# A change to a kernel

A Trainium2 kernel in raw Bass. Each change is traced through the code before it is run; then its result is given, and at the end why.

## The inputs

The reference program's inputs, by name, type and shape:

~~~text
dense_ctx: float32 [2048, 16]
ids: int32 [2048, 39]
tbl_0: float32 [1000, 16]
tbl_1: float32 [125000, 16]
tbl_2: float32 [1250, 16]
tbl_3: float32 [12500, 16]
tbl_4: float32 [125000, 16]
tbl_5: float32 [1000, 16]
tbl_6: float32 [1000, 16]
tbl_7: float32 [125000, 16]
tbl_8: float32 [1250, 16]
tbl_9: float32 [1250, 16]
tbl_10: float32 [125000, 16]
tbl_11: float32 [125000, 16]
tbl_12: float32 [1000, 16]
tbl_13: float32 [12500, 16]
tbl_14: float32 [1250, 16]
tbl_15: float32 [12500, 16]
tbl_16: float32 [1000, 16]
tbl_17: float32 [1000, 16]
tbl_18: float32 [125000, 16]
tbl_19: float32 [1000, 16]
tbl_20: float32 [125000, 16]
tbl_21: float32 [1250, 16]
tbl_22: float32 [12500, 16]
tbl_23: float32 [1250, 16]
tbl_24: float32 [125000, 16]
tbl_25: float32 [1000, 16]
tbl_26: float32 [12500, 16]
tbl_27: float32 [12500, 16]
tbl_28: float32 [1000, 16]
tbl_29: float32 [12500, 16]
tbl_30: float32 [12500, 16]
tbl_31: float32 [1000, 16]
tbl_32: float32 [125000, 16]
tbl_33: float32 [125000, 16]
tbl_34: float32 [1000, 16]
tbl_35: float32 [12500, 16]
tbl_36: float32 [12500, 16]
tbl_37: float32 [12500, 16]
tbl_38: float32 [1000, 16]
W_top1: float32 [272, 512]
b_top1: float32 [512]
W_top2: float32 [512, 256]
b_top2: float32 [256]
W_top3: float32 [256, 1]
L0_rec_w0: float32 [39, 39, 128]
L0_rec_w1: float32 [39, 64, 128]
L0_rec_w2: float32 [39, 64, 128]
L0_rec_b0: float32 [128]
L0_rec_b1: float32 [128]
L0_rec_b2: float32 [128]
~~~

## The kernel

This version passes the check below.

~~~python
import numpy as np
import concourse.bass as bass
from concourse import mybir
from concourse.alu_op_type import AluOpType as ALU
from contextlib import ExitStack
BATCH, FIELDS, DIM = 2048, 39, 16
MAPS = 128
HALF = MAPS // 2
ROWS = 128
GROUPS = BATCH // ROWS
CHAN = DIM // 2
COLS = ROWS * CHAN
BANK = 512
CHUNKS = 2 * GROUPS
SHIFTS = FIELDS // 2 + 1
PER0 = 3
N0 = -(-SHIFTS // PER0)
N1 = -(-FIELDS // 2)
TILES = N1 + N0 + N1
LO = 64
SPLIT = LO + FIELDS
TRIPLE = FIELDS * PER0
PERIODIC = N1 * MAPS
BACK = PERIODIC + TRIPLE + PER0 * (N0 - 1)
PICK_W = BACK + TRIPLE
D1, D2, D3, DENSE = 272, 512, 256, 16
PAIRED = range(0, N1)
SQUARED = range(N1, N1 + N0)
LAST = range(N1 + N0, TILES)
PLAN = "FFFFFFFFFFFFFFFFFFFFFFFFFFFFFFFFFFFFFFFFFFFFFFF"
LAG = 3
SUB = 2
NF, NR, NS = 6, 0, 0
OFFSET = 9
def layer_of(j):
    return 1 if j in PAIRED else 0 if j in SQUARED else 2
def rows_of(j):
    if j in SQUARED:
        u = j - N1
        return FIELDS * min(PER0, SHIFTS - PER0 * u)
    t = j if j in PAIRED else j - N1 - N0
    return HALF * min(2, FIELDS - 2 * t)
def rank(j, kinds):
    return sum(PLAN[i] in kinds for i in range(j))
def earlier(j, kinds, ring):
    mine = rank(j, kinds) % ring
    for i in reversed(range(j)):
        if PLAN[i] in kinds and rank(i, kinds) % ring == mine:
            return 0, i
    for i in reversed(range(TILES)):
        if PLAN[i] in kinds and rank(i, kinds) % ring == mine:
            return 1, i
class Turn:
    def __init__(self, loop, plus):
        self.loop, self.plus = loop, plus
        self.fixed, self.odd = loop is None, plus % 2
    def shift(self, n):
        return Turn(self.loop, self.plus + n)
    def number(self):
        return self.plus
    def real(self):
        return not self.fixed or 0 <= self.plus < CHUNKS
    def count(self, per, plus):
        return self.linear(2 * per, per * self.plus + plus)
    def group(self, per, plus):
        return self.linear(per, per * (self.plus // 2) + plus)
    def linear(self, per, plus):
        return plus if self.fixed else self.loop * per + plus
def turns(engine, emit, loops=GROUPS - 1):
    for j in range(TILES):
        emit(Turn(None, -1), j)
    for p in range(2 * TILES + OFFSET):
        emit(Turn(None, p // TILES), p % TILES)
    with engine.Fori(1, loops) as g:
        for p in range(OFFSET, OFFSET + 2 * TILES):
            emit(Turn(g, p // TILES), p % TILES)
    for p in range(2 * loops * TILES + OFFSET, CHUNKS * TILES + OFFSET):
        emit(Turn(None, p // TILES), p % TILES)
def build(nc, a, out):
    f32, f32r, i32 = mybir.dt.float32, mybir.dt.float32r, mybir.dt.int32
    ACT, AX = mybir.ActivationFunctionType, mybir.AxisListType
    SPLITS = "VG"
    plan_f, plan_r = PLAN.count("F"), TILES - PLAN.count("F")
    first_r = sum(PLAN[j] in SPLITS for j in SQUARED)
    ctx = ExitStack()
    with ctx:
        def sb(name, shape, dt=f32):
            return ctx.enter_context(nc.sbuf_tensor(name, shape, dt))
        def ps(name, banks):
            return ctx.enter_context(nc.psum_tensor(name, [128, banks * BANK], f32))
        def sem(name):
            return ctx.enter_context(nc.semaphore(name))
        spread = sb("spread", [128, N1, COLS])
        w_plain = sb("w_plain", [128, max(plan_f, 1), MAPS])
        w_high = sb("w_high", [128, max(plan_r, 1), MAPS], f32r)
        w_low = sb("w_low", [128, max(plan_r, 1), MAPS], f32r)
        pick = sb("pick", [SPLIT, PICK_W], f32r)
        ident = sb("ident", [128, 128])
        bias = sb("bias", [128, 3])
        mark = sb("mark", [128, 2])
        rows_id = sb("rows_id", [ROWS, FIELDS], i32)
        landed = sb("landed", [ROWS, FIELDS, DIM])
        rows_x = sb("rows_x", [ROWS, FIELDS, DIM])
        x_split = sb("x_split", [SPLIT, COLS], f32r)
        x_thrice = sb("x_thrice", [TRIPLE, COLS])
        maps1 = sb("maps1", [128, COLS])
        direct01 = sb("direct01", [128, COLS])
        direct2 = sb("direct2", [128, COLS])
        sums = sb("sums", [128, 2, 2, ROWS])
        feats = sb("feats", [128, 2, BATCH])
        prod_f = sb("prod_f", [128, NF, COLS])
        if plan_r:
            prod_r = sb("prod_r", [128, NR, COLS])
            high = sb("high", [128, NS, COLS], f32r)
            low = sb("low", [128, NS, COLS], f32r)
        zacc = [ps("zacc_a", 2), ps("zacc_b", 2)]
        maps2 = ps("maps2", 2)
        side = [ps("side_a", 1), ps("side_b", 1)]
        s_const = sem("s_const")
        s_wload = sem("s_wload")
        s_zero = sem("s_zero")
        s_prep = sem("s_prep")
        s_fold = sem("s_fold")
        s_ids = sem("s_ids")
        s_mark = sem("s_mark")
        s_gather = sem("s_gather")
        s_rows = sem("s_rows")
        s_side = sem("s_side")
        s_high = sem("s_high")
        s_low = sem("s_low")
        s_thrice = sem("s_thrice")
        s_spread = sem("s_spread")
        s_prod = sem("s_prod")
        s_square = sem("s_square")
        s_round = sem("s_round")
        s_lowv = sem("s_lowv")
        s_lowg = sem("s_lowg")
        s_mm = sem("s_mm")
        s_z0 = sem("s_z0")
        s_z1 = sem("s_z1")
        s_z2 = sem("s_z2")
        s_sum01 = sem("s_sum01")
        s_sum2 = sem("s_sum2")
        s_feat = sem("s_feat")
        s_mlp = sem("s_mlp")
        s_dense = sem("s_dense")
        s_dense_c = sem("s_dense_c")
        s_h = sem("s_h")
        s_hc = sem("s_hc")
        s_out = sem("s_out")
        def n_kind(turn, j, kinds):
            at_start = sum(PLAN[i] in kinds for i in SQUARED)
            if turn.fixed and turn.number() < 0:
                return rank(j, kinds) - rank(N1, kinds)
            if turn.fixed and turn.number() == CHUNKS - 1 and j in LAST:
                return turn.count(rank(TILES, kinds), rank(j, kinds))
            return turn.count(rank(TILES, kinds), at_start + rank(j, kinds))
        def n_tile(turn, j):
            return n_kind(turn, j, "FVG")
        def n_prod(turn, j):
            return turn.count(2 * N1, j if j in PAIRED else j - N0)
        def n_square(turn, j):
            return turn.shift(1).count(2 * N0, 2 * (j - N1))
        def n_side(turn, use):
            return turn.count(SIDES, use)
        TURN_X, THRICE, SQUARE_X, SPREAD_X = 0, 2, 4, 4 + 2 * N0
        SIDES = SPREAD_X + 2 * N1
        def has(turn, j):
            if j in SQUARED:
                return turn.shift(1).real()
            return turn.real()
        def before(turn, j, kinds, ring):
            back, i = earlier(j, kinds, ring)
            then = turn.shift(-back) if back else turn
            if then.fixed and not has(then, i):
                return before(then, i, kinds, ring) if then.number() >= 0 or i in LAST else None
            return then, i
        def slot(j, kinds, ring):
            return rank(j, kinds) % ring
        staged = spread[:, :, :].rearrange("p t c -> p (t c)")
        st0a = staged[:, 0:N0 * MAPS].rearrange("p (t s) -> p t s", s=MAPS)
        st0b = staged[:, N0 * MAPS:2 * N0 * MAPS].rearrange("p (t s) -> p t s", s=MAPS)
        st1 = staged[:, 2 * N0 * MAPS:(2 * N0 + N1) * MAPS].rearrange("p (t s) -> p t s", s=MAPS)
        st2 = staged[:, (2 * N0 + N1) * MAPS:(2 * N0 + 2 * N1) * MAPS].rearrange("p (t s) -> p t s", s=MAPS)
        st_pick = staged[0:SPLIT, 8192:8192 + PICK_W]
        at = [0]
        def mlp(parts, n):
            at[0] += n
            return staged[0:parts, at[0] - n:at[0]]
        m_w1 = mlp(128, 2 * D2).rearrange("p (t n) -> p t n", t=2)
        m_w1d = mlp(DENSE, D2)
        m_w2 = mlp(128, 4 * D3).rearrange("p (t n) -> p t n", t=4)
        m_w3 = mlp(128, 2)
        m_b1 = mlp(128, 4)
        m_b2 = mlp(128, 2)
        m_dense = mlp(128, GROUPS * DENSE).rearrange("p (g e) -> p g e", e=DENSE)
        m_ctx = mlp(DENSE, BATCH)
        m_h1 = mlp(128, 2 * 4 * BANK).rearrange("p (b t n) -> p b t n", b=2, t=4)
        m_h2 = mlp(128, 2 * 2 * BANK).rearrange("p (b t n) -> p b t n", b=2, t=2)
        m_y = mlp(1, BATCH)
        def mlp_bank(n, m):
            k = 7 * n + m
            return zacc[k % 4 // 2][:, k % 2 * BANK:(k % 2 + 1) * BANK]
        w0, w1, w2 = a["L0_rec_w0"], a["L0_rec_w1"], a["L0_rec_w2"]
        FULL = N1 - 1
        block = ctx.enter_context(nc.Block())
        @block.sync
        def _(sp):
            n_w = 0
            sp.dma_start(st_pick, a["pick"]).then_inc(s_const, 16)
            sp.dma_start(ident[:, :], a["ident"]).then_inc(s_const, 16)
            for n, b in enumerate(("L0_rec_b0", "L0_rec_b1", "L0_rec_b2")):
                sp.dma_start(bias[:, n:n + 1], a[b].rearrange("(p o) -> p o", o=1)).then_inc(s_const, 16)
            for w, st in ((w1, st1), (w2, st2)):
                flat = w.rearrange("h k s -> (h k) s")
                sp.dma_start(st[:, 0:FULL, :], flat[0:FULL * 128, :].rearrange("(t p) s -> p t s", p=128)
                             ).then_inc(s_wload, 16)
                sp.dma_start(st[0:HALF, FULL, :], flat[FULL * 128:, :]).then_inc(s_wload, 16)
            flat = w0.rearrange("h k s -> (h k) s")
            sp.wait_ge(s_zero, 1)
            for u, s, lo, hi in W0_RUNS:
                f, g = (lo - s) % FIELDS, (lo + PER0 * u) % FIELDS
                for st, start in ((st0a, f * FIELDS + g), (st0b, g * FIELDS + f)):
                    if st is st0b and u == s == 0:
                        continue
                    stop = start + (hi - lo - 1) * (FIELDS + 1) + 1
                    sp.dma_start(st[s * FIELDS + lo:s * FIELDS + hi, u, :], flat[start:stop:FIELDS + 1, :]
                                 ).then_inc(s_wload, 16)
            ids = a["ids"]
            sp.dma_start(rows_id[:, :], ids[0:ROWS, :]).then_inc(s_ids, 16)
            with sp.Fori(1, GROUPS) as g:
                sp.wait_ge(s_gather, g * (16 * FIELDS))
                sp.dma_start(rows_id[:, :], ids[bass.ds(g * ROWS, ROWS), :]).then_inc(s_ids, 16)
            sp.wait_ge(s_prod, 2 * N1 * CHUNKS)
            wt1, wt2 = a["W_top1"], a["W_top2"]
            loads = [
                (m_w1[0:HALF, 0, :], wt1[HALF:2 * HALF, :]), (m_w1[HALF:128, 0, :], wt1[0:HALF, :]),
                (m_w1[:, 1, :], wt1[MAPS:2 * MAPS, :]), (m_w1d, wt1[2 * MAPS:D1, :]),
                (m_w2, wt2.rearrange("(t p) n -> p t n", p=128)),
                (m_w3, a["W_top3"].rearrange("(t p) o -> p (t o)", p=128)),
                (m_b1, a["b_top1"].rearrange("(t p) -> p t", p=128)),
                (m_b2, a["b_top2"].rearrange("(t p) -> p t", p=128)),
                (m_dense, a["dense_ctx"].rearrange("(g p) e -> p g e", p=128)),
            ]
            assert len(loads) == MLP_LOADS
            for dst, src in loads:
                sp.dma_start(dst, src, allow_slow_non_contiguous=True).then_inc(s_mlp, 16)
            sp.wait_ge(s_hc, 28)
            sp.dma_start(out.rearrange("b o -> o b"), m_y[0:1, :]).then_inc(s_out, 16)
            sp.wait_ge(s_out, 16)
        @block.gpsimd
        def _(pool):
            tables = [a[f"tbl_{f}"] for f in range(FIELDS)]
            nc.gpsimd.memset(mark[:, :], 0.0).then_inc(s_mark, 1)
            def gather(f):
                nc.gpsimd.indirect_dma_start(
                    out=landed[:, f, :], out_offset=None, in_=tables[f],
                    in_offset=bass.IndirectOffsetOnAxis(ap=rows_id[:, f:f + 1], axis=0),
                ).then_inc(s_gather, 16)
            def emit(turn, j):
                if turn.fixed and turn.number() == -1 and j == 0:
                    pool.wait_ge(s_ids, 16)
                    for f in range(FIELDS):
                        gather(f)
                nxt = turn.shift(3 if turn.odd else 2)
                half = FIELDS // 2 + 1
                f = j if turn.odd else half + j
                if nxt.real() and f < (half if turn.odd else FIELDS):
                    if turn.odd and j == 0:
                        pool.wait_ge(s_ids, nxt.group(16, 16))
                        pool.wait_ge(s_rows, nxt.group(1, 0))
                        pool.wait_ge(s_mark, nxt.group(1, 0))
                        nc.gpsimd.tensor_tensor(mark[:, 0:1], mark[:, 0:1], mark[:, 1:2], ALU.add
                                                ).then_inc(s_mark, 1)
                    gather(f)
                if PLAN[j] == "G" and has(turn, j):
                    s = slot(j, SPLITS, NS)
                    p = slot(j, SPLITS, NR)
                    rows = rows_of(j)
                    pool.wait_ge(s_round, n_kind(turn, j, SPLITS) + 1)
                    was = before(turn, j, SPLITS, NS)
                    if was:
                        pool.wait_ge(s_mm, n_tile(*was) + 1)
                    nc.gpsimd.tensor_tensor(low[0:rows, s, :], prod_r[0:rows, p, :], high[0:rows, s, :],
                                            ALU.subtract).then_inc(s_lowg, 1)
            turns(pool, emit, GROUPS - 2)
        @block.scalar
        def _(act):
            def take(turn, layer):
                z = zacc[(turn.odd + {1: 0, 0: 1, 2: 0}[layer]) % 2]
                b = bias[:, layer:layer + 1]
                if layer == 2:
                    act.wait_ge(s_mm, n_tile(turn, TILES - 1) + 1)
                    if not turn.fixed or turn.number() > 0:
                        act.wait_ge(s_sum2, turn.count(1, 0))
                    nc.scalar.activation(direct2[:, :], z[:, :], ACT.Relu, bias=b).then_inc(s_z2, 1)
                    return
                if layer == 0:
                    act.wait_ge(s_mm, n_tile(turn, N1 + N0 - 1) + 1)
                    if turn.real():
                        act.wait_ge(s_prod, turn.count(2 * N1, N1))
                        act.wait_ge(s_sum01, turn.count(1, 1))
                    to, keep, s = maps1, HALF, s_z0
                else:
                    act.wait_ge(s_mm, n_tile(turn, N1 - 1) + 1)
                    if not turn.fixed or turn.number() > 0:
                        act.wait_ge(s_prod, turn.count(2 * N1, 0))
                        act.wait_ge(s_sum01, turn.count(1, 0))
                    to, keep, s = maps2, 0, s_z1
                nc.scalar.activation(to[0:HALF, :], z[0:HALF, :], ACT.Relu, bias=b[0:HALF, :])
                nc.scalar.activation(to[HALF:128, :], z[0:HALF, :], ACT.Relu, bias=b[0:HALF, :])
                nc.scalar.activation(direct01[keep:keep + HALF, :], z[HALF:128, :], ACT.Relu,
                                     bias=b[HALF:128, :]).then_inc(s, 1)
            def spread_tile(turn, t):
                nxt = turn.shift(1)
                rows = rows_of(t)
                for hf in range(2):
                    use = SPREAD_X + 2 * t + hf
                    act.wait_ge(s_side, n_side(nxt, use) + 1)
                    if turn.real() and hf == 0:
                        act.wait_ge(s_prod, n_prod(turn, N1 + N0 + t) + 1)
                    nc.scalar.activation(spread[0:rows, t, hf * BANK:(hf + 1) * BANK],
                                         side[use % 2][0:rows, :], ACT.Copy).then_inc(s_spread, 1)
            def emit(turn, j):
                nxt, last = turn.shift(1), turn.shift(-1)
                if turn.fixed and turn.number() == -1 and j == 0:
                    act.wait_ge(s_gather, 16 * FIELDS)
                    nc.scalar.activation(rows_x[:, :, :], landed[:, :, :], ACT.Copy).then_inc(s_rows, 1)
                    act.wait_ge(s_const, 16 * 5)
                    act.wait_ge(s_prep, 1)
                    act.wait_ge(s_zero, 2)
                if PLAN[j] in SPLITS and has(turn, j):
                    s, p, rows = slot(j, SPLITS, NS), slot(j, SPLITS, NR), rows_of(j)
                    if j in SQUARED:
                        act.wait_ge(s_square, n_square(turn, j) + 2)
                    else:
                        act.wait_ge(s_prod, n_prod(turn, j) + 1)
                    was = before(turn, j, SPLITS, NS)
                    if was:
                        act.wait_ge(s_mm, n_tile(*was) + 1)
                    nc.scalar.activation(high[0:rows, s, :], prod_r[0:rows, p, :], ACT.Copy
                                         ).then_inc(s_round, 1)
                if nxt.real():
                    if j in (1 + LAG, 3 + LAG):
                        hf = (j - 1 - LAG) // 2
                        act.wait_ge(s_side, n_side(nxt, TURN_X + hf) + 1)
                        nc.scalar.activation(x_split[0:FIELDS, hf * BANK:(hf + 1) * BANK],
                                             side[hf][0:FIELDS, :], ACT.Copy).then_inc(s_high, 1)
                    if j in (8 + LAG, 9 + LAG):
                        hf = j - 8 - LAG
                        act.wait_ge(s_side, n_side(nxt, THRICE + hf) + 1)
                        if turn.real():
                            act.wait_ge(s_square, turn.count(2 * N0, 2 * N0))
                        nc.scalar.activation(x_thrice[:, hf * BANK:(hf + 1) * BANK],
                                             side[hf][0:TRIPLE, :], ACT.Copy).then_inc(s_thrice, 1)
                    if j == N1 + N0 - 1 + LAG:
                        take(turn, 0)
                    t = j - N1 - N0 - LAG
                    if 0 <= t:
                        spread_tile(turn, t)
                if j < LAG and turn.real():
                    spread_tile(last, N1 - LAG + j)
                if j == N1 - 1 + LAG and turn.real():
                    take(turn, 1)
                if j == LAG - 1 and last.real():
                    take(last, 2)
                if j == 40 and not turn.odd and turn.shift(2).real():
                    act.wait_ge(s_gather, turn.group(16 * FIELDS, 2 * 16 * FIELDS))
                    act.wait_ge(s_side, n_side(nxt, TURN_X + 1) + 1)
                    nc.scalar.activation(rows_x[:, :, :], landed[:, :, :], ACT.Copy).then_inc(s_rows, 1)
            turns(act, emit)
            act.wait_ge(s_mlp, 16 * MLP_LOADS)
            for n in range(4):
                act.wait_ge(s_dense, n + 1)
                nc.scalar.activation(m_ctx[:, n * BANK:(n + 1) * BANK], side[n % 2][0:DENSE, :], ACT.Copy
                                     ).then_inc(s_dense_c, 1)
            for n in range(4):
                for m in range(7):
                    act.wait_ge(s_h, 7 * n + m + 1)
                    bank = mlp_bank(n, m)
                    if m < 4:
                        nc.scalar.activation(m_h1[:, n % 2, m, :], bank, ACT.Relu, bias=m_b1[:, m:m + 1]
                                             ).then_inc(s_hc, 1)
                    elif m < 6:
                        nc.scalar.activation(m_h2[:, n % 2, m - 4, :], bank, ACT.Relu, bias=m_b2[:, m - 4:m - 3]
                                             ).then_inc(s_hc, 1)
                    else:
                        nc.scalar.activation(m_y[0:1, n * BANK:(n + 1) * BANK], bank[0:1, :], ACT.Copy
                                             ).then_inc(s_hc, 1)
        @block.vector
        def _(dve):
            nc.vector.memset(st0b[:, 0, :], 0.0).then_inc(s_zero, 1)
            nc.vector.memset(x_split[32:64, :].bitcast(f32), 0.0).then_inc(s_zero, 1)
            dve.wait_ge(s_const, 16 * 5)
            nc.vector.tensor_copy(pick[:, :], st_pick)
            dve.wait_ge(s_wload, 16 * N_WLOADS)
            nc.vector.tensor_tensor(st0a[0:TRIPLE, 0:N0 - 1, :], st0a[0:TRIPLE, 0:N0 - 1, :], st0b[0:TRIPLE, 0:N0 - 1, :],
                                    ALU.add)
            tail = rows_of(N1 + N0 - 1)
            nc.vector.tensor_tensor(st0a[0:tail, N0 - 1, :], st0a[0:tail, N0 - 1, :], st0b[0:tail, N0 - 1, :],
                                    ALU.add).then_inc(s_fold, 1)
            dve.wait_ge(s_fold, 1)
            for j in range(TILES):
                rows = rows_of(j)
                src = (st1[0:rows, j, :] if j in PAIRED else st0a[0:rows, j - N1, :] if j in SQUARED
                       else st2[0:rows, j - N1 - N0, :])
                if PLAN[j] == "F":
                    last = nc.vector.tensor_copy(w_plain[0:rows, rank(j, "F"), :], src)
                else:
                    last = nc.vector.tensor_copy(w_high[0:rows, rank(j, SPLITS), :], src)
            last.then_inc(s_fold, 1)
            dve.wait_ge(s_fold, 2)
            for j in range(TILES):
                rows = rows_of(j)
                src = (st1[0:rows, j, :] if j in PAIRED else st0a[0:rows, j - N1, :] if j in SQUARED
                       else st2[0:rows, j - N1 - N0, :])
                if PLAN[j] != "F":
                    r = rank(j, SPLITS)
                    last = nc.vector.tensor_tensor(w_low[0:rows, r, :], src, w_high[0:rows, r, :], ALU.subtract)
            if plan_r:
                last.then_inc(s_fold, 1)
                dve.wait_ge(s_fold, 3)
            nc.vector.memset(sums[:, :, :, :], 0.0).then_inc(s_prep, 1)
            def low_part(turn, j):
                s, p, rows = slot(j, SPLITS, NS), slot(j, SPLITS, NR), rows_of(j)
                dve.wait_ge(s_round, n_kind(turn, j, SPLITS) + 1)
                was = before(turn, j, SPLITS, NS)
                if was:
                    dve.wait_ge(s_mm, n_tile(*was) + 1)
                nc.vector.tensor_tensor(low[0:rows, s, :], prod_r[0:rows, p, :], high[0:rows, s, :],
                                        ALU.subtract).then_inc(s_lowv, 1)
            def product(turn, j):
                rows = rows_of(j)
                if PLAN[j] == "F":
                    to = prod_f[0:rows, slot(j, "F", NF), :]
                    was = before(turn, j, "F", NF)
                    if was:
                        dve.wait_ge(s_mm, n_tile(*was) + 1)
                else:
                    to = prod_r[0:rows, slot(j, SPLITS, NR), :]
                    was = before(turn, j, SPLITS, NR)
                    if was:
                        k = PLAN[was[1]]
                        dve.wait_ge(s_lowv if k == "V" else s_lowg, n_kind(*was, k) + 1)
                if j in SQUARED:
                    u, nxt = j - N1, turn.shift(1)
                    if u == 0:
                        dve.wait_ge(s_thrice, nxt.count(2, 2))
                    for hf in range(2):
                        use = SQUARE_X + 2 * u + hf
                        dve.wait_ge(s_side, n_side(nxt, use) + 1)
                        nc.vector.tensor_tensor(to[:, hf * BANK:(hf + 1) * BANK], side[use % 2][0:rows, :],
                                                x_thrice[0:rows, hf * BANK:(hf + 1) * BANK], ALU.mult
                                                ).then_inc(s_square, 1)
                    return
                t = j if j in PAIRED else j - N1 - N0
                if j in PAIRED:
                    if t == 0:
                        dve.wait_ge(s_z0, turn.count(1, 1))
                    dve.wait_ge(s_spread, turn.count(2 * N1, 2 * t + 2))
                elif t == 0:
                    dve.wait_ge(s_z1, turn.count(1, 1))
                maps = maps1 if j in PAIRED else maps2
                nc.vector.tensor_tensor(to, spread[0:rows, t, :], maps[0:rows, :], ALU.mult).then_inc(s_prod, 1)
            def channel_sum(turn, which):
                src, ready, done = ((direct01, s_z1, s_sum01), (direct2, s_z2, s_sum2))[which]
                dve.wait_ge(ready, turn.count(1, 1))
                if not turn.odd and (not turn.fixed or turn.number() > 0):
                    dve.wait_ge(s_feat, turn.count(1, 0))
                nc.vector.tensor_reduce(sums[:, which, turn.odd, :],
                                        src[:, :].rearrange("p (d b) -> p b d", b=ROWS), AX.X, ALU.add
                                        ).then_inc(done, 1)
            def feature(turn, which):
                dve.wait_ge((s_sum01, s_sum2)[which], turn.count(1, 1))
                nc.vector.tensor_tensor(feats[:, which, bass.ds(turn.group(ROWS, 0), ROWS)],
                                        sums[:, which, 0, :], sums[:, which, 1, :], ALU.add).then_inc(s_feat, 1)
            def emit(turn, j):
                nxt, last = turn.shift(1), turn.shift(-1)
                if has(turn, j):
                    product(turn, j)
                then, i = (turn, j - SUB) if j >= SUB else (last, j - SUB + TILES)
                if PLAN[i] == "V" and has(then, i):
                    low_part(then, i)
                if nxt.real() and j in (7, 8):
                    hf = j - 7
                    dve.wait_ge(s_high, nxt.count(2, hf + 1))
                    nc.vector.tensor_tensor(x_split[LO:SPLIT, hf * BANK:(hf + 1) * BANK], side[hf][0:FIELDS, :],
                                            x_split[0:FIELDS, hf * BANK:(hf + 1) * BANK], ALU.subtract
                                            ).then_inc(s_low, 1)
                if turn.real() and j == N1 + LAG + 2:
                    channel_sum(turn, 0)
                if turn.real() and turn.odd and j == N1 + LAG + 4:
                    feature(turn, 0)
                if last.real() and j == LAG + 2:
                    channel_sum(last, 1)
                if last.real() and last.odd and j == LAG + 4:
                    feature(last, 1)
            turns(dve, emit)
        @block.tensor
        def _(pe):
            def contract(turn, j):
                layer = layer_of(j)
                z = zacc[(turn.odd + {1: 0, 0: 1, 2: 0}[layer]) % 2]
                rows = rows_of(j)
                of = {1: PAIRED, 0: SQUARED, 2: LAST}[layer]
                first, last = j == of[0], j == of[-1]
                if first and layer == 1:
                    pe.wait_ge(s_z0, turn.count(1, 1))
                    if not turn.fixed or turn.number() > 0:
                        pe.wait_ge(s_z1, turn.count(1, 0))
                if first and layer == 0 and turn.real():
                    if not turn.fixed or turn.number() > 0:
                        pe.wait_ge(s_z2, turn.count(1, 0))
                if first and layer == 2:
                    pe.wait_ge(s_z1, turn.count(1, 1))
                def mm(hf, w, x, start, stop):
                    return nc.tensor.matmul(z[:, hf * BANK:(hf + 1) * BANK], w, x[:, hf * BANK:(hf + 1) * BANK],
                                            start=start, stop=stop)
                if PLAN[j] == "F":
                    if j in SQUARED:
                        pe.wait_ge(s_square, n_square(turn, j) + 2)
                    else:
                        pe.wait_ge(s_prod, n_prod(turn, j) + 1)
                    x = prod_f[0:rows, slot(j, "F", NF), :]
                    for hf in range(2):
                        done = mm(hf, w_plain[0:rows, rank(j, "F"), :], x, first, last)
                else:
                    s, r = slot(j, SPLITS, NS), rank(j, SPLITS)
                    wh, wl = w_high[0:rows, r, :], w_low[0:rows, r, :]
                    pe.wait_ge(s_round, n_kind(turn, j, SPLITS) + 1)
                    for hf in range(2):
                        mm(hf, wl, high[0:rows, s, :], first, False)
                    for hf in range(2):
                        mm(hf, wh, high[0:rows, s, :], False, False)
                    k = PLAN[j]
                    pe.wait_ge(s_lowv if k == "V" else s_lowg, n_kind(turn, j, k) + 1)
                    for hf in range(2):
                        done = mm(hf, wh, low[0:rows, s, :], False, last)
                done.then_inc(s_mm, 1)
            def side_work(turn, j):
                nxt = turn.shift(1)
                if not nxt.real():
                    return
                xh = [x_split[:, hf * BANK:(hf + 1) * BANK] for hf in range(2)]
                if j in (1, 3):
                    hf = (j - 1) // 2
                    if hf == 0:
                        pe.wait_ge(s_rows, nxt.group(1, 1))
                    if turn.real():
                        pe.wait_ge(s_spread, turn.count(2 * N1, 2 * N1 - 1 + hf))
                    for d in range(CHAN // 2):
                        done = nc.tensor.matmul(side[hf][0:FIELDS, d * ROWS:(d + 1) * ROWS],
                                                rows_x[:, :, nxt.odd * CHAN + hf * CHAN // 2 + d], ident[:, :],
                                                start=d == 0, stop=d == CHAN // 2 - 1, skip_group_check=True)
                    done.then_inc(s_side, 1)
                if j in (8, 9):
                    hf = j - 8
                    pe.wait_ge(s_low, nxt.count(2, hf + 1))
                    nc.tensor.matmul(side[hf][0:TRIPLE, :],
                                     pick[:, BACK:BACK + TRIPLE], xh[hf],
                                     start=True, stop=True).then_inc(s_side, 1)
                u = j - N1 + 3
                if 0 <= u < N0:
                    sel = pick[:, PERIODIC + PER0 * u:PERIODIC + PER0 * u + TRIPLE]
                    for hf in range(2):
                        if u == 0:
                            pe.wait_ge(s_thrice, nxt.count(2, hf + 1))
                        else:
                            pe.wait_ge(s_square, nxt.count(2 * N0, 2 * u - 1 + hf))
                        nc.tensor.matmul(side[hf][0:TRIPLE, :], sel, xh[hf],
                                         start=True, stop=True).then_inc(s_side, 1)
                t = j - N1 - N0
                if 0 <= t:
                    for hf in range(2):
                        if t == 0:
                            pe.wait_ge(s_square, nxt.count(2 * N0, 2 * N0 - 1 + hf))
                        else:
                            pe.wait_ge(s_spread, nxt.count(2 * N1, 2 * t - 1 + hf))
                        nc.tensor.matmul(side[hf][:, :], pick[:, t * MAPS:(t + 1) * MAPS], xh[hf],
                                         start=True, stop=True).then_inc(s_side, 1)
            def emit(turn, j):
                if turn.fixed and turn.number() == -1 and j == 0:
                    pe.wait_ge(s_const, 16 * 5)
                    pe.wait_ge(s_prep, 1)
                if has(turn, j):
                    contract(turn, j)
                side_work(turn, j)
            turns(pe, emit)
            pe.wait_ge(s_mlp, 16 * MLP_LOADS)
            for n in range(4):
                if n >= 2:
                    pe.wait_ge(s_dense_c, n - 1)
                for g in range(4):
                    done = nc.tensor.matmul(side[n % 2][0:DENSE, g * ROWS:(g + 1) * ROWS], m_dense[:, 4 * n + g, :],
                                            ident[:, :], start=g == 0, stop=g == 3, skip_group_check=True)
                done.then_inc(s_dense, 1)
            pe.wait_ge(s_feat, 2 * GROUPS)
            pe.wait_ge(s_z2, CHUNKS)
            for n in range(4):
                cols = slice(n * BANK, (n + 1) * BANK)
                for m in range(7):
                    k = 7 * n + m
                    if m == 0:
                        pe.wait_ge(s_dense_c, n + 1)
                    if m in (4, 6):
                        pe.wait_ge(s_hc, k)
                    elif k >= 4:
                        pe.wait_ge(s_hc, k - 3)
                    bank = mlp_bank(n, m)
                    if m < 4:
                        ms = slice(m * 128, (m + 1) * 128)
                        nc.tensor.matmul(bank, m_w1[:, 0, ms], feats[:, 0, cols], start=True, stop=False)
                        nc.tensor.matmul(bank, m_w1[:, 1, ms], feats[:, 1, cols], start=False, stop=False)
                        done = nc.tensor.matmul(bank, m_w1d[:, ms], m_ctx[:, cols], start=False, stop=True)
                    elif m < 6:
                        ms = slice((m - 4) * 128, (m - 3) * 128)
                        for q in range(4):
                            done = nc.tensor.matmul(bank, m_w2[:, q, ms], m_h1[:, n % 2, q, :],
                                                    start=q == 0, stop=q == 3)
                    else:
                        for q in range(2):
                            done = nc.tensor.matmul(bank[0:1, :], m_w3[:, q:q + 1], m_h2[:, n % 2, q, :],
                                                    start=q == 0, stop=q == 1)
                    done.then_inc(s_h, 1)
MLP_LOADS = 9
def w0_runs():
    runs = []
    for j in range(SHIFTS):
        u, s = divmod(j, PER0)
        cuts = sorted({0, s, FIELDS - PER0 * u, FIELDS})
        runs += [(u, s, lo, hi) for lo, hi in zip(cuts, cuts[1:])]
    return runs
W0_RUNS = w0_runs()
N_WLOADS = 4 + 2 * len(W0_RUNS) - sum(u == s == 0 for u, s, _, _ in W0_RUNS)
def selections():
    pick = np.zeros((SPLIT, PICK_W), np.float32)
    for at in (0, LO):
        for f in range(FIELDS):
            pick[at + f, f * HALF:(f + 1) * HALF] = 1.0
            pick[at + f, PERIODIC + f:BACK:FIELDS] = 1.0
            for s in range(PER0):
                pick[at + f, BACK + s * FIELDS + (f + s) % FIELDS] = 1.0
    return pick
def kernel(**inputs):
    import concourse.bacc as _bacc
    from concourse.bass_utils import run_bass_kernel_spmd as _run
    nc = _bacc.Bacc("TRN2", target_bir_lowering=False, num_devices=1)
    arrays, args = {}, {}
    given = {name: np.ascontiguousarray(x) for name, x in inputs.items()}
    given["pick"] = selections()
    given["ident"] = np.eye(128, dtype=np.float32)
    for name, x in given.items():
        arrays[f"in_{name}"] = x
        args[name] = nc.dram_tensor(f"in_{name}", x.shape, mybir.dt.from_np(x.dtype), kind="ExternalInput").ap()
    out = nc.dram_tensor("out", (BATCH, 1), mybir.dt.float32, kind="ExternalOutput").ap()
    build(nc, args, out)
    return _run(nc, [arrays], core_ids=[0]).results[0]["out"]
~~~

## The check

Each version is built for the chip and then run in the instruction-level simulator with its race detector on. The run must end, and the outputs must be finite and agree with the reference within bounds. A version can fail by a data race, a semaphore race, a deadlock, NaN or inf, wrong values, a read of memory that it has not written, or a refusal by the build. The simulator fills memory that was never written with NaN and refuses most reads of bytes that still belong to an earlier tile.

## Change 1, to the kernel above

~~~diff
--- before.py
+++ after.py
@@ -30,7 +30,7 @@
 PLAN = "FFFFFFFFFFFFFFFFFFFFFFFFFFFFFFFFFFFFFFFFFFFFFFF"
 LAG = 3
 SUB = 2
-NF, NR, NS = 6, 0, 0
+NP, NS = 6, 0
 OFFSET = 9
 def layer_of(j):
     return 1 if j in PAIRED else 0 if j in SQUARED else 2
@@ -79,9 +79,10 @@
 def build(nc, a, out):
     f32, f32r, i32 = mybir.dt.float32, mybir.dt.float32r, mybir.dt.int32
     ACT, AX = mybir.ActivationFunctionType, mybir.AxisListType
-    SPLITS = "VG"
+    ALL, SPLITS = "FVG", "VG"
     plan_f, plan_r = PLAN.count("F"), TILES - PLAN.count("F")
     first_r = sum(PLAN[j] in SPLITS for j in SQUARED)
+    kept = nc.dram_tensor("features", (GROUPS, 128, 2 * ROWS), f32, kind="Internal").ap()
     ctx = ExitStack()
     with ctx:
         def sb(name, shape, dt=f32):
@@ -107,10 +108,9 @@
         direct01 = sb("direct01", [128, COLS])
         direct2 = sb("direct2", [128, COLS])
         sums = sb("sums", [128, 2, 2, ROWS])
-        feats = sb("feats", [128, 2, BATCH])
-        prod_f = sb("prod_f", [128, NF, COLS])
+        feat = sb("feat", [128, 2, ROWS])
+        prod = sb("prod", [128, NP, COLS])
         if plan_r:
-            prod_r = sb("prod_r", [128, NR, COLS])
             high = sb("high", [128, NS, COLS], f32r)
             low = sb("low", [128, NS, COLS], f32r)
         zacc = [ps("zacc_a", 2), ps("zacc_b", 2)]
@@ -142,6 +142,8 @@
         s_sum01 = sem("s_sum01")
         s_sum2 = sem("s_sum2")
         s_feat = sem("s_feat")
+        s_kept = sem("s_kept")
+        s_feats = sem("s_feats")
         s_mlp = sem("s_mlp")
         s_dense = sem("s_dense")
         s_dense_c = sem("s_dense_c")
@@ -156,7 +158,7 @@
                 return turn.count(rank(TILES, kinds), rank(j, kinds))
             return turn.count(rank(TILES, kinds), at_start + rank(j, kinds))
         def n_tile(turn, j):
-            return n_kind(turn, j, "FVG")
+            return n_kind(turn, j, ALL)
         def n_prod(turn, j):
             return turn.count(2 * N1, j if j in PAIRED else j - N0)
         def n_square(turn, j):
@@ -198,6 +200,7 @@
         m_h1 = mlp(128, 2 * 4 * BANK).rearrange("p (b t n) -> p b t n", b=2, t=4)
         m_h2 = mlp(128, 2 * 2 * BANK).rearrange("p (b t n) -> p b t n", b=2, t=2)
         m_y = mlp(1, BATCH)
+        m_feats = mlp(128, GROUPS * 2 * ROWS).rearrange("p (g w b) -> p g w b", g=GROUPS, w=2)
         def mlp_bank(n, m):
             k = 7 * n + m
             return zacc[k % 4 // 2][:, k % 2 * BANK:(k % 2 + 1) * BANK]
@@ -206,7 +209,8 @@
         block = ctx.enter_context(nc.Block())
         @block.sync
         def _(sp):
-            n_w = 0
+            ids = a["ids"]
+            sp.dma_start(rows_id[:, :], ids[0:ROWS, :]).then_inc(s_ids, 16)
             sp.dma_start(st_pick, a["pick"]).then_inc(s_const, 16)
             sp.dma_start(ident[:, :], a["ident"]).then_inc(s_const, 16)
             for n, b in enumerate(("L0_rec_b0", "L0_rec_b1", "L0_rec_b2")):
@@ -226,8 +230,6 @@
                     stop = start + (hi - lo - 1) * (FIELDS + 1) + 1
                     sp.dma_start(st[s * FIELDS + lo:s * FIELDS + hi, u, :], flat[start:stop:FIELDS + 1, :]
                                  ).then_inc(s_wload, 16)
-            ids = a["ids"]
-            sp.dma_start(rows_id[:, :], ids[0:ROWS, :]).then_inc(s_ids, 16)
             with sp.Fori(1, GROUPS) as g:
                 sp.wait_ge(s_gather, g * (16 * FIELDS))
                 sp.dma_start(rows_id[:, :], ids[bass.ds(g * ROWS, ROWS), :]).then_inc(s_ids, 16)
@@ -243,8 +245,13 @@
                 (m_dense, a["dense_ctx"].rearrange("(g p) e -> p g e", p=128)),
             ]
             assert len(loads) == MLP_LOADS
+            PER = BANK // ROWS
             for dst, src in loads:
                 sp.dma_start(dst, src, allow_slow_non_contiguous=True).then_inc(s_mlp, 16)
+            for n in range(4):
+                sp.wait_ge(s_kept, 16 * PER * (n + 1))
+                sp.dma_start(m_feats[:, PER * n:PER * (n + 1), :, :].rearrange("p g w b -> p g (w b)"),
+                             kept[PER * n:PER * (n + 1), :, :].rearrange("g p c -> p g c")).then_inc(s_feats, 16)
             sp.wait_ge(s_hc, 28)
             sp.dma_start(out.rearrange("b o -> o b"), m_y[0:1, :]).then_inc(s_out, 16)
             sp.wait_ge(s_out, 16)
@@ -275,13 +282,13 @@
                     gather(f)
                 if PLAN[j] == "G" and has(turn, j):
                     s = slot(j, SPLITS, NS)
-                    p = slot(j, SPLITS, NR)
+                    p = slot(j, ALL, NP)
                     rows = rows_of(j)
                     pool.wait_ge(s_round, n_kind(turn, j, SPLITS) + 1)
                     was = before(turn, j, SPLITS, NS)
                     if was:
                         pool.wait_ge(s_mm, n_tile(*was) + 1)
-                    nc.gpsimd.tensor_tensor(low[0:rows, s, :], prod_r[0:rows, p, :], high[0:rows, s, :],
+                    nc.gpsimd.tensor_tensor(low[0:rows, s, :], prod[0:rows, p, :], high[0:rows, s, :],
                                             ALU.subtract).then_inc(s_lowg, 1)
             turns(pool, emit, GROUPS - 2)
         @block.scalar
@@ -330,7 +337,7 @@
                     act.wait_ge(s_prep, 1)
                     act.wait_ge(s_zero, 2)
                 if PLAN[j] in SPLITS and has(turn, j):
-                    s, p, rows = slot(j, SPLITS, NS), slot(j, SPLITS, NR), rows_of(j)
+                    s, p, rows = slot(j, SPLITS, NS), slot(j, ALL, NP), rows_of(j)
                     if j in SQUARED:
                         act.wait_ge(s_square, n_square(turn, j) + 2)
                     else:
@@ -338,7 +345,7 @@
                     was = before(turn, j, SPLITS, NS)
                     if was:
                         act.wait_ge(s_mm, n_tile(*was) + 1)
-                    nc.scalar.activation(high[0:rows, s, :], prod_r[0:rows, p, :], ACT.Copy
+                    nc.scalar.activation(high[0:rows, s, :], prod[0:rows, p, :], ACT.Copy
                                          ).then_inc(s_round, 1)
                 if nxt.real():
                     if j in (1 + LAG, 3 + LAG):
@@ -364,11 +371,18 @@
                     take(turn, 1)
                 if j == LAG - 1 and last.real():
                     take(last, 2)
+                if j == 12 and not turn.odd and turn.shift(-2).real():
+                    before_ = turn.shift(-2)
+                    act.wait_ge(s_feat, before_.group(2, 2))
+                    act.dma_start(kept[bass.ds(before_.group(1, 0), 1), :, :].rearrange("g p c -> p (g c)"),
+                                  feat[:, :, :].rearrange("p w b -> p (w b)")).then_inc(s_kept, 16)
                 if j == 40 and not turn.odd and turn.shift(2).real():
                     act.wait_ge(s_gather, turn.group(16 * FIELDS, 2 * 16 * FIELDS))
                     act.wait_ge(s_side, n_side(nxt, TURN_X + 1) + 1)
                     nc.scalar.activation(rows_x[:, :, :], landed[:, :, :], ACT.Copy).then_inc(s_rows, 1)
             turns(act, emit)
+            act.wait_ge(s_feat, 2 * GROUPS)
+            act.dma_start(kept[GROUPS - 1, :, :], feat[:, :, :].rearrange("p w b -> p (w b)")).then_inc(s_kept, 16)
             act.wait_ge(s_mlp, 16 * MLP_LOADS)
             for n in range(4):
                 act.wait_ge(s_dense, n + 1)
@@ -422,25 +436,22 @@
                 dve.wait_ge(s_fold, 3)
             nc.vector.memset(sums[:, :, :, :], 0.0).then_inc(s_prep, 1)
             def low_part(turn, j):
-                s, p, rows = slot(j, SPLITS, NS), slot(j, SPLITS, NR), rows_of(j)
+                s, p, rows = slot(j, SPLITS, NS), slot(j, ALL, NP), rows_of(j)
                 dve.wait_ge(s_round, n_kind(turn, j, SPLITS) + 1)
                 was = before(turn, j, SPLITS, NS)
                 if was:
                     dve.wait_ge(s_mm, n_tile(*was) + 1)
-                nc.vector.tensor_tensor(low[0:rows, s, :], prod_r[0:rows, p, :], high[0:rows, s, :],
+                nc.vector.tensor_tensor(low[0:rows, s, :], prod[0:rows, p, :], high[0:rows, s, :],
                                         ALU.subtract).then_inc(s_lowv, 1)
             def product(turn, j):
                 rows = rows_of(j)
-                if PLAN[j] == "F":
-                    to = prod_f[0:rows, slot(j, "F", NF), :]
-                    was = before(turn, j, "F", NF)
-                    if was:
+                to = prod[0:rows, slot(j, ALL, NP), :]
+                was = before(turn, j, ALL, NP)
+                if was:
+                    k = PLAN[was[1]]
+                    if k == "F":
                         dve.wait_ge(s_mm, n_tile(*was) + 1)
-                else:
-                    to = prod_r[0:rows, slot(j, SPLITS, NR), :]
-                    was = before(turn, j, SPLITS, NR)
-                    if was:
-                        k = PLAN[was[1]]
+                    else:
                         dve.wait_ge(s_lowv if k == "V" else s_lowg, n_kind(*was, k) + 1)
                 if j in SQUARED:
                     u, nxt = j - N1, turn.shift(1)
@@ -472,7 +483,9 @@
                                         ).then_inc(done, 1)
             def feature(turn, which):
                 dve.wait_ge((s_sum01, s_sum2)[which], turn.count(1, 1))
-                nc.vector.tensor_tensor(feats[:, which, bass.ds(turn.group(ROWS, 0), ROWS)],
+                if which == 0 and (not turn.fixed or turn.number() > 1):
+                    dve.wait_ge(s_kept, turn.group(16, 0))
+                nc.vector.tensor_tensor(feat[:, which, :],
                                         sums[:, which, 0, :], sums[:, which, 1, :], ALU.add).then_inc(s_feat, 1)
             def emit(turn, j):
                 nxt, last = turn.shift(1), turn.shift(-1)
@@ -521,7 +534,7 @@
                         pe.wait_ge(s_square, n_square(turn, j) + 2)
                     else:
                         pe.wait_ge(s_prod, n_prod(turn, j) + 1)
-                    x = prod_f[0:rows, slot(j, "F", NF), :]
+                    x = prod[0:rows, slot(j, ALL, NP), :]
                     for hf in range(2):
                         done = mm(hf, w_plain[0:rows, rank(j, "F"), :], x, first, last)
                 else:
@@ -594,14 +607,15 @@
                     done = nc.tensor.matmul(side[n % 2][0:DENSE, g * ROWS:(g + 1) * ROWS], m_dense[:, 4 * n + g, :],
                                             ident[:, :], start=g == 0, stop=g == 3, skip_group_check=True)
                 done.then_inc(s_dense, 1)
-            pe.wait_ge(s_feat, 2 * GROUPS)
             pe.wait_ge(s_z2, CHUNKS)
             for n in range(4):
                 cols = slice(n * BANK, (n + 1) * BANK)
+                x = m_feats[:, n * BANK // ROWS:(n + 1) * BANK // ROWS, :, :]
                 for m in range(7):
                     k = 7 * n + m
                     if m == 0:
                         pe.wait_ge(s_dense_c, n + 1)
+                        pe.wait_ge(s_feats, 16 * (n + 1))
                     if m in (4, 6):
                         pe.wait_ge(s_hc, k)
                     elif k >= 4:
@@ -609,8 +623,8 @@
                     bank = mlp_bank(n, m)
                     if m < 4:
                         ms = slice(m * 128, (m + 1) * 128)
-                        nc.tensor.matmul(bank, m_w1[:, 0, ms], feats[:, 0, cols], start=True, stop=False)
-                        nc.tensor.matmul(bank, m_w1[:, 1, ms], feats[:, 1, cols], start=False, stop=False)
+                        nc.tensor.matmul(bank, m_w1[:, 0, ms], x[:, :, 0, :], start=True, stop=False)
+                        nc.tensor.matmul(bank, m_w1[:, 1, ms], x[:, :, 1, :], start=False, stop=False)
                         done = nc.tensor.matmul(bank, m_w1d[:, ms], m_ctx[:, cols], start=False, stop=True)
                     elif m < 6:
                         ms = slice((m - 4) * 128, (m - 3) * 128)
~~~

### Trace

1. The diff, in order.
 - `NF, NR, NS` becomes `NP, NS = 6, 0`.
 - `ALL` is added, and an Internal DRAM tensor `kept` of (16, 128, 256) f32.
 - `feats` (16 KiB per partition) becomes `feat` (1 KiB). `prod_f` and `prod_r` become `prod`.
 - Semaphores `s_kept` and `s_feats` are added. `n_tile` uses `ALL`.
 - `m_feats` is cut from `staged`.
 - The first `rows_id` load moves to the head of SP's queue.
 - SP gains four loads `kept` -> `m_feats`, each adding 16 to `s_feats`.
 - Pool, ACT, DVE and PE use `prod` with `slot(j, ALL, NP)`.
 - ACT stores `feat` to `kept` at j == 12 of even turns, and once after the turns.
 - `feature` waits on `s_kept` and writes `feat`.
 - PE drops `wait_ge(s_feat, 2 * GROUPS)`, adds `wait_ge(s_feats, 16 * (n + 1))` and reads `x[:, :, w, :]`.

2. Product ring. `PLAN` is all F, so `rank(j, "FVG")` equals `rank(j, "F")` and `NP` equals the old `NF` = 6. In `product`, k is always "F", so the wait is the same `s_mm` count. `plan_r` is 0, so `high` and `low` are neither made nor used. No read of `NF`, `NR`, `prod_f` or `prod_r` remains.

3. Space in `staged`: N1 * COLS = 20 * 1024 = 20480 floats. The pieces are 1024 + 512 + 1024 + 2 + 4 + 2 + 256 + 2048 + 4096 + 2048 + 2048 = 13064, and `m_feats` adds 16 * 2 * 128 = 4096, giving 17160. This fits, and `m_feats` overlaps no other MLP piece. SBUF use shrinks by 15 KiB.

4. Could `m_feats` land on live `spread` data? SP has passed `sp.wait_ge(s_prod, 2 * N1 * CHUNKS)` = 1280, so the last product has read `spread`, and each product followed its spread writes. Closed by that wait.

5. Moved ids load. It is the only increment of `s_ids` before the loop, and the pool waits for 16. Gathers now start earlier, but they write only `landed`, which ACT copies after `s_gather` reaches 16 * 39. The loop's reload of `rows_id` still waits for `g * (16 * FIELDS)`.

6. Stores to `kept`, first trips. Turn 0, j 12: `turn.shift(-2)` is -2, not real, so nothing is stored. For turn 2, j 12 lies in the loop with g = 1, plus 0. `before_` has plus -2, so `group(2, 2)` = 2g - 2 + 2 = 2 and `group(1, 0)` = g - 1 = 0. `s_feat` is 2 after `feature(1, 0)` (turn 1, j 27) and `feature(1, 1)` (turn 2, j 7). Middle, g = 8: wait 16, row 7. Turn 30 is fixed: wait 30, row 14. Turn 32 stops at j 8, so row 15 comes from the trailing store after `s_feat` >= 32. All 16 rows are written.

7. Is `feat` overwritten while a store reads it? `feature(3, 0)` waits for `group(16, 0)` = 16 with g = 1; turn 31 waits for 240. Turn 1 skips the wait, as nothing has been stored. The `which == 1` write follows on the same DVE queue after that wait. Store g needs both features of group g, and the first of these waited for stores 0 to g-1. Thus only one `s_kept` increment of 16 is in flight at any time, and every multiple of 16 names a definite set of stores.

8. Deadlock through ACT's new wait? DVE reaches turn 2g, j 7 needing `s_high` (ACT j 4 and 6), `s_z2` (ACT j 2) and the spread tiles of ACT j 0 to 2. Nothing needs ACT past j 12. The reverse wait, at turn 2g+1, j 27, needs ACT only at turn 2g, j 12. No cycle.

9. Shapes. `"g p c -> p (g c)"` merges g of size 1 with c; the builder's treatment of the merge is not printed, and as an access pattern it is 128 rows of 256 floats. The moving operand `x[:, :, 0, :]` is [128, 4, 128] with steps 256 and 1, which is 512 elements for one bank. Columns come as group then batch row, the same order as the old `feats[:, 0, cols]`. DRAM and SBUF are legal ends for an ACT-issued DMA. Whether the builder objects to 3-D against 2-D is not printed.

10. The DRAM read of `kept`: SP waits for 64, 128, 192, 256. By step 7, these mean rows 0-3, 0-7, 0-11 and 0-15 have landed. This pair is ordered.

11. `s_feats`: can one wait be met by different increments? SP runs
`for n in range(4): sp.wait_ge(s_kept, 16 * PER * (n + 1))` followed by a load with `.then_inc(s_feats, 16)`.
SP first waits for the last product, at turn 31. Before turn 31's feature 0, `s_kept` has to be 240, and that feature is at j 27, ahead of the LAST products up to j 46. So the waits for 64, 128 and 192 are already satisfied, and loads 0, 1 and 2 go out back to back with no wait on one another. PE has `pe.wait_ge(s_feats, 16 * (n + 1))`: 16 at n = 0, then 32, 48, 64.

12. Does being on one SP queue order these loads? The Trainium skill's page "DMA: Bandwidth & Descriptors" says completion is not FIFO per issuing engine: up to 16 SDMA engines finish independently and each posts +1. It warns that two in-flight DMAs sharing one semaphore let a wait for 16(k+1) pass before DMA k has landed. Here 16 can be made of, say, 12 increments from load 0 and 4 from load 1, while part of `m_feats[:, 0:4]` is not yet written.

13. Does another PE wait cover it? `s_z2` and `s_dense_c` say nothing about these loads. `s_mlp` at 144 was met by the nine earlier loads only. The removed `s_feat` wait concerned DVE writes. Nothing holds load 1 until load 0 is complete. Of the older shared DMA semaphores, `s_const` 80, `s_wload` 16 * N_WLOADS and `s_mlp` 144 are waited for at full totals, `s_gather` at whole groups, and `s_ids` with one load in flight at a time. The first three waits on `s_feats` are for partial totals with later loads possibly in flight, so this pattern is new.

14. Weighing. The ring, the store protocol, space and addresses close. The open fault is the shared `s_feats`: a wait for 16 with up to three loads in flight can be met by different increments, and the unordered read of `m_feats` is its consequence. The access order is wrong whatever values a lucky timing gives. The forecast is a semaphore race at PE's first wait on `s_feats`; the doubt is whether the detector treats loads of one queue as ordered.

Verdict before the run: it fails with a semaphore race (chance of passing: 30 in 100).

### Result

The version failed with a semaphore race.

~~~text
SemaphoreRace: PE (I-5059) waits for semaphore $127 s_feats >= 16, which can be met by SP (I-190) (incremented it to 16) and also by SP (I-194) (incremented it to 48): on hardware the wait may pass after either.
~~~

## Trying a fix

Step 11 found this: the wait is PE's `s_feats` >= 16, SP (I-190) is load 0 and SP (I-194), reaching 48, is load 2. A repair must order each load after the previous load's increments; waiting in SP's loop keeps the single semaphore and all PE totals.

~~~diff
--- before.py
+++ after.py
@@ -253,4 +253,5 @@
                 sp.dma_start(m_feats[:, PER * n:PER * (n + 1), :, :].rearrange("p g w b -> p g (w b)"),
                              kept[PER * n:PER * (n + 1), :, :].rearrange("g p c -> p g c")).then_inc(s_feats, 16)
+                sp.wait_ge(s_feats, 16 * (n + 1))
             sp.wait_ge(s_hc, 28)
             sp.dma_start(out.rearrange("b o -> o b"), m_y[0:1, :]).then_inc(s_out, 16)
~~~

Load n + 1 now starts only after all 16 increments of load n, so the totals 16, 32, 48 and 64 each name complete loads. SP waits only on its own loads, which need nothing from PE, so no cycle appears. The stores on `s_kept` are already one at a time by step 7. The remaining risk is a second fault in the features' DRAM round trip or in the new matmul operand, hidden by the early stop. Chance of passing: 89 in 100.

The patched version passed the check.

The run confirms that the patch cures the race; it was not run on a chip. It adds more order than needed: loads to disjoint parts of `m_feats` no longer overlap. "A repair must order each load" is too strong, since a semaphore per load would do. The loads do not "need nothing from PE": all four follow SP's `s_prod` wait, whose products wait for `s_mm`, and load 3's `s_kept` >= 256 rests on PE's last tile. All of that PE work precedes PE's `s_feats` waits, so there is still no cycle.

## Why change 1 failed

The deciding rule is in the Trainium skill's DMA page: a DMA's SDMA engines finish independently, so two DMAs in flight on one semaphore can together fill a count. A chip could be harmed as well: PE could read part of `m_feats[:, 0:4]` before it is written (not run). The kernel before change 1 had no such loads: it read `feats` from SBUF after `pe.wait_ge(s_feat, 2 * GROUPS)`.

The trace in hindsight. The forecast was right, and by the reported cause. Steps 11 to 13 decided it.

Step 14 is false in "up to three loads in flight". Load 3 waits only for `s_kept` >= 256, which does not depend on load 0 having completed, so the failing version allows four. Step 8 overstates one need: at j 7 DVE waits for `nxt.count(2, hf + 1)` with hf = 0, which is ACT's j 4 only, and ACT's j 6 is needed first at j 8. Its conclusion of no cycle stands.

The recounts hold: 13064 and 17160 floats, 1280, rows 0 to 15 of `kept`, and `s_kept` waits of 16 and 240.

The result settles the doubt about loads on one queue: the checker does not treat them as ordered. It also settles step 9's open point on the printed shapes, since the build accepted them. The patched version's pass shows that the values that go through `kept` and `m_feats` agree with the reference.

To carry over. When a consumer waits for a partial total, such as 16, 32 or 48, on a semaphore that several DMAs increment, look at each DMA that the wait does not count. It must be ordered after that wait, or after the increments that the wait counts; otherwise the DMAs need separate semaphores or the consumer has to wait for the full total. Being issued from one queue does not order their completions.
